# A change to a kernel

A Trainium2 kernel in raw Bass. Each change is traced through the code before it is run; then its result is given, and at the end why.

## The inputs

From the reference program:

~~~python
kernel_name = 'mk_cond_resid_d2_seqx_r4_bbf4a2'
~~~

The reference program's inputs, by name, type and shape:

~~~text
x: float32 [4, 512, 256]
cond_8: float32 [4, 8]
L0_cond_weight: float32 [8, 256, 256]
L0_cond_mask: float32 [256, 256]
L0_cond_bias: float32 [256]
L1_cond_skill_gate: float32 [8, 256, 1024]
L1_cond_skill_up: float32 [8, 256, 1024]
L1_cond_skill_down: float32 [8, 1024, 256]
L1_cond_shared_gate: float32 [256, 1024]
L1_cond_shared_up: float32 [256, 1024]
L1_cond_shared_down: float32 [1024, 256]
~~~

## The kernel

This version passes the check below.

~~~python
from contextlib import ExitStack
import concourse.bass as bass
from concourse import mybir
P = 128
F32 = mybir.dt.float32
F32R = mybir.dt.float32r
U32 = mybir.dt.uint32
ALU = mybir.AluOpType
ACT = mybir.ActivationFunctionType
AX_X = mybir.AxisListType.X
TOP_K = 2
SCALE = 1.0 / 12
LAG = 2
FINAL = 3
FIRST = 2
RAW_SLOTS = 8
RING = 8
H_SLOTS = LAG + 1
SPLIT_LEAD = 4
WARM_UP = 5
L0_STEP = 13
def build(nc, xT, cond, l0_w, l0_mask, experts, shared, outT):
    B, _, HH, T = xT.shape
    G = l0_w.shape[0]
    E, CHUNKS, _, WC = experts.shape
    D = HH * P
    L0C = HH * D
    GATE, UP, DOWN = 0, D, 2 * D
    STEPS = (1 + TOP_K) * CHUNKS
    ECH = TOP_K * CHUNKS
    OUT_PIECES = [(hh, slice(0, T)) for hh in range(HH - 1)] + [(HH - 1, slice(t, t + T // 2)) for t in (0, T // 2)]
    TOPPED = B
    ROUTED_SHIFTED = TOPPED + 1
    assert RAW_SLOTS == CHUNKS == RING and STEPS % 2 == 0 and STEPS % H_SLOTS == 0 and G == E == 8
    with ExitStack() as ctx:
        def sb(name, shape, dt=F32):
            return ctx.enter_context(nc.sbuf_tensor(name, shape, dt))
        def psum(name, shape):
            return ctx.enter_context(nc.psum_tensor(name, shape, F32))
        def sem(name):
            return ctx.enter_context(nc.semaphore(name))
        cond_row = sb("cond_row", [1, B * E])
        ones = sb("ones", [1, P])
        cond_all = sb("cond_all", [P, B, E])
        top = sb("top", [P, B, 8])
        top_idx = sb("top_idx", [P, B, 8], U32)
        shifted = sb("shifted", [P, B, 8])
        exps = sb("exps", [P, B, 8])
        exp_sum = sb("exp_sum", [P, B])
        exp_rsum = sb("exp_rsum", [P, B])
        probs = sb("probs", [P, B, 8])
        pair_sum = sb("pair_sum", [P, B])
        pair_rsum = sb("pair_rsum", [P, B])
        pair = sb("pair", [P, B, TOP_K])
        pair_rest = sb("pair_rest", [P, B, TOP_K])
        route_w = sb("route_w", [P, B * TOP_K])
        cond_cur = sb("cond_cur", [P, G])
        route_cur = sb("route_cur", [P, TOP_K])
        ident = sb("ident", [P, P])
        ident_r = sb("ident_r", [P, P], F32R)
        l0_raw = sb("l0_raw", [P, G, L0C])
        mask = sb("mask", [P, HH, D + 1])
        l0_acc = sb("l0_acc", [P, L0C])
        l0_hi = sb("l0_hi", [P, L0C], F32R)
        l0_lo = sb("l0_lo", [P, L0C], F32R)
        x_in = sb("x_in", [P, HH, T])
        x_hi = sb("x_hi", [P, HH, T], F32R)
        x_lo = sb("x_lo", [P, HH, T], F32R)
        x1 = sb("x1", [P, 2 * HH * T])
        x1_hi = sb("x1_hi", [P, 2 * HH * T], F32R)
        x1_lo = sb("x1_lo", [P, 2 * HH * T], F32R)
        raw = sb("raw", [P, RAW_SLOTS, WC])
        sh_hi = sb("sh_hi", [P, CHUNKS, WC], F32R)
        sh_lo = sb("sh_lo", [P, CHUNKS, WC], F32R)
        ex_hi = sb("ex_hi", [P, RING, WC], F32R)
        ex_lo = sb("ex_lo", [P, RING, WC], F32R)
        gelu = sb("gelu", [P, 2, T])
        h_hi = sb("h_hi", [P, H_SLOTS, T], F32R)
        h_lo = sb("h_lo", [P, H_SLOTS, T], F32R)
        out_sb = sb("out_sb", [P, HH, T])
        diag = out_sb[:].rearrange("p h t -> p (h t)").rearrange("p (g m) -> p g m", m=P)
        zeros = h_hi[:, H_SLOTS - 1]
        g_ps = psum("g_ps", [P, 2, T])
        u_ps = psum("u_ps", [P, 2, T])
        o_ps = psum("o_ps", [P, HH, T])
        l0_ps = psum("l0_ps", [P, HH, T])
        FINAL_PS = [l0_ps[:, 0], l0_ps[:, 1, 0:T // 2], g_ps[:, 0, 0:T // 2]]
        mix_ps = u_ps[:, 1, 0:D]
        idle_ps = g_ps[:, 1]
        cond_ps = l0_ps[:, 0, 0:B * E]
        zeroed = sem("zeroed")
        ident_done = sem("ident_done")
        ident_r_done = sem("ident_r_done")
        diag_done = sem("diag_done")
        mixed = sem("mixed")
        cond_in = sem("cond_in")
        cond_spread = sem("cond_spread")
        cond_ready = sem("cond_ready")
        ones_done = sem("ones_done")
        l0_in = [sem(f"l0_in{g}") for g in range(G)]
        mask_in = [sem(f"mask_in{oh}") for oh in range(HH)]
        x_loaded = [sem(f"x_loaded{hh}") for hh in range(HH)]
        raw_in = [sem(f"raw_in{i}") for i in range(RAW_SLOTS)]
        routed = sem("routed")
        indexed = sem("indexed")
        weighed = sem("weighed")
        exp_done = sem("exp_done")
        cond_picked = sem("cond_picked")
        route_picked = sem("route_picked")
        combined = sem("combined")
        masked = sem("masked")
        l0_hi_done = sem("l0_hi_done")
        l0_lo_done = sem("l0_lo_done")
        x_hi_done = sem("x_hi_done")
        x_lo_done = sem("x_lo_done")
        l0_done = sem("l0_done")
        x1_done = sem("x1_done")
        x1_hi_done = sem("x1_hi_done")
        x1_lo_done = sem("x1_lo_done")
        w_hi_done = sem("w_hi_done")
        w_lo_done = sem("w_lo_done")
        part_hi_done = sem("part_hi_done")
        part_lo_done = sem("part_lo_done")
        g_done = sem("g_done")
        u_done = sem("u_done")
        gelu_done = sem("gelu_done")
        h_done = sem("h_done")
        h_hi_done = sem("h_hi_done")
        h_lo_done = sem("h_lo_done")
        down_done = sem("down_done")
        sum0_done = sem("sum0_done")
        out_done = sem("out_done")
        last_out_done = sem("last_out_done")
        rest_done = sem("rest_done")
        final_done = sem("final_done")
        stored = sem("stored")
        def bias_of(oh):
            return mask[:, oh, D:D + 1]
        def x1_at(t, b, hh):
            at = (b % 2) * (HH * T) + hh * T
            return t[:, bass.ds(at, T)]
        block = ctx.enter_context(nc.Block())
        @block.sync
        def _(sp):
            def load_x_half(b, hh):
                sp.dma_start(x_in[:, hh], xT[bass.ds(b, 1), :, hh].rearrange("a p t -> (a p) t")).then_inc(x_loaded[hh], 16)
            def load_x(b):
                sp.wait_ge(x1_done, HH * b)
                for hh in range(HH):
                    load_x_half(b, hh)
            def load_l0(g):
                sp.dma_start(l0_raw[:, g], l0_w[g]).then_inc(l0_in[g], 16)
            def load_expert(b, j, e):
                sp.wait_ge(w_lo_done, ECH * b + CHUNKS + j - RAW_SLOTS + 1)
                src = experts[bass.ds(e, 1), j % CHUNKS].rearrange("a p w -> (a p) w")
                sp.dma_start(raw[:, j % RAW_SLOTS], src).then_inc(raw_in[j % RAW_SLOTS], 16)
            def expert_of(b, k):
                return sp.value_load(top_idx[0:1, bass.ds(b, 1), k], min_val=0, max_val=E - 1)
            def batch(b, with_next):
                if with_next and not isinstance(b, int):
                    load_x(b + 1)
                e = expert_of(b, 1)
                for j in range(CHUNKS, ECH):
                    load_expert(b, j, e)
                if with_next:
                    e = expert_of(b + 1, 0)
                    for j in range(CHUNKS):
                        load_expert(b + 1, j, e)
                for i, (hh, tokens) in enumerate(OUT_PIECES):
                    if with_next:
                        sp.wait_ge(out_done, len(OUT_PIECES) * b + i + 2)
                    elif i != 1:
                        sp.wait_ge(last_out_done, i + 1)
                    if with_next or i != 1:
                        dst = outT[bass.ds(b, 1), :, hh, tokens].rearrange("a p t -> (a p) t")
                        sp.dma_start(dst, out_sb[:, hh, tokens]).then_inc(stored, 16)
            sp.sem_inc(stored, 1)
            for g in range(2):
                load_l0(g)
            load_x_half(0, 0)
            for g in range(2, 4):
                load_l0(g)
            load_x_half(0, 1)
            for g in range(4, G):
                load_l0(g)
            for oh in range(HH):
                sp.dma_start(mask[:, oh], l0_mask[oh]).then_inc(mask_in[oh], 16)
            for c in range(CHUNKS):
                sp.dma_start(raw[:, c % RAW_SLOTS], shared[c]).then_inc(raw_in[c % RAW_SLOTS], 16)
            load_x(1)
            sp.wait_ge(indexed, B)
            e = expert_of(0, 0)
            for j in range(CHUNKS):
                load_expert(0, j, e)
            batch(0, True)
            with sp.Fori(1, B - 1) as b:
                batch(b, True)
            batch(B - 1, False)
            sp.wait_ge(stored, 16 * len(OUT_PIECES) * B + 1)
        @block.tensor
        def _(pe):
            def mix_l0(g):
                pe.wait_ge(diag_done, g + 1)
                pe.wait_ge(l0_in[g], 16)
                mm = pe.matmul(mix_ps, diag[:, g], l0_raw[:, g, D:2 * D], start=(g == 0), stop=(g == G - 1))
                if g == G - 1:
                    mm.then_inc(mixed, 1)
            def pass_x():
                pe.wait_ge(ident_r_done, 1)
                for hh in range(HH):
                    pe.wait_ge(x_hi_done, hh + 1)
                    pe.matmul(l0_ps[:, hh], ident_r[:], x_hi[:, hh], start=True, stop=False)
                    pe.wait_ge(x_lo_done, hh + 1)
                    pe.matmul(l0_ps[:, hh], ident_r[:], x_lo[:, hh], start=False, stop=False)
            def first_layer_0():
                for oh in range(HH):
                    pe.wait_ge(l0_hi_done, oh + 1)
                    for x in (x_hi, x_lo):
                        for th in range(HH):
                            at = oh * D + th * P
                            pe.matmul(l0_ps[:, oh], l0_hi[:, at:at + P], x[:, th], start=False, stop=False)
                    pe.wait_ge(l0_lo_done, oh + 1)
                    for th in range(HH):
                        at = oh * D + th * P
                        mm = pe.matmul(l0_ps[:, oh], l0_lo[:, at:at + P], x_hi[:, th], start=False, stop=(th == HH - 1))
                    mm.then_inc(l0_done, 1)
            def first_layer(b):
                pe.wait_ge(x1_done, HH * b)
                for oh in range(HH):
                    for th in range(HH):
                        for w, w_done in ((l0_hi, l0_hi_done), (l0_lo, l0_lo_done)):
                            if th == 0:
                                pe.wait_ge(w_done, HH * b + oh + 1)
                            if oh == 0 and w is l0_hi:
                                pe.wait_ge(x_hi_done, HH * b + th + 1)
                            at = oh * D + th * P
                            pe.matmul(l0_ps[:, oh], w[:, at:at + P], x_hi[:, th], start=(th == 0 and w is l0_hi), stop=False)
                pe.wait_ge(x_lo_done, HH * b + HH)
                for oh in range(HH):
                    for th in range(HH):
                        at = oh * D + th * P
                        mm = pe.matmul(l0_ps[:, oh], l0_hi[:, at:at + P], x_lo[:, th], start=False, stop=(th == HH - 1))
                    mm.then_inc(l0_done, 1)
            def weights(s):
                if s < CHUNKS:
                    return sh_hi[:, s], sh_lo[:, s]
                return ex_hi[:, (s - CHUNKS) % RING], ex_lo[:, (s - CHUNKS) % RING]
            def gate_up(b, s):
                n = STEPS * b + s
                w_hi, w_lo = weights(s)
                by_parts = isinstance(b, int) and b == 0 and s < FIRST
                if by_parts:
                    pass
                elif s < CHUNKS:
                    pe.wait_ge(w_lo_done, s + 1)
                else:
                    pe.wait_ge(w_lo_done, ECH * b + s + 1)
                gate, up = (g_ps[:, s % 2], GATE), (u_ps[:, s % 2], UP)
                for hh in range(HH):
                    if s == 0:
                        pe.wait_ge(x1_hi_done, HH * b + hh + 1)
                    for (ps, off), free in ((gate, gelu_done), (up, h_lo_done)):
                        if hh == 0 and (not isinstance(n, int) or n >= 2):
                            pe.wait_ge(free, n - 1)
                        at = off + hh * P
                        for w in (w_hi, w_lo):
                            if by_parts and hh == 0:
                                pe.wait_ge(part_hi_done if w is w_hi else part_lo_done, 2 * s + (off == UP) + 1)
                            pe.matmul(ps, w[:, at:at + P], x1_at(x1_hi, b, hh), start=(hh == 0 and w is w_hi), stop=False)
                for (ps, off), done in ((gate, g_done), (up, u_done)):
                    for hh in range(HH):
                        if s == 0 and off == GATE:
                            pe.wait_ge(x1_lo_done, HH * b + hh + 1)
                        at = off + hh * P
                        mm = pe.matmul(ps, w_hi[:, at:at + P], x1_at(x1_lo, b, hh), start=False, stop=(hh == HH - 1))
                    mm.then_inc(done, 1)
            def down(b, s):
                n = STEPS * b + s
                w_hi, w_lo = weights(s)
                pe.wait_ge(h_lo_done, n + 1)
                if s == 0:
                    pe.wait_ge(out_done, len(OUT_PIECES) * b + 1)
                closes = isinstance(b, int) and b == B - 1 and s == STEPS - FINAL - 1
                for oh in range(HH):
                    at = DOWN + oh * P
                    for i, (w, x) in enumerate(((w_hi, h_hi), (w_hi, h_lo), (w_lo, h_hi))):
                        mm = pe.matmul(o_ps[:, oh], w[:, at:at + P], x[:, s % H_SLOTS], start=(s == 0 and i == 0), stop=((closes or s == STEPS - 1) and i == 2))
                    if s == STEPS - 1 and oh == 0:
                        mm.then_inc(sum0_done, 1)
                mm.then_inc(down_done, 1)
            def final_down(s):
                w_hi, w_lo = weights(s)
                pe.wait_ge(h_lo_done, STEPS * (B - 1) + s + 1)
                if s == STEPS - FINAL:
                    pe.wait_ge(gelu_done, STEPS * B - 1)
                for ps, (oh, tokens) in zip(FINAL_PS, OUT_PIECES):
                    at = DOWN + oh * P
                    for i, (w, x) in enumerate(((w_hi, h_hi), (w_hi, h_lo), (w_lo, h_hi))):
                        mm = pe.matmul(ps, w[:, at:at + P], x[:, s % H_SLOTS, tokens], start=(s == STEPS - FINAL and i == 0), stop=(s == STEPS - 1 and i == 2))
                    if s == STEPS - 1:
                        mm.then_inc(final_done, 1)
            def batch(b, with_next):
                for s in range(STEPS):
                    if s + LAG < STEPS:
                        gate_up(b, s + LAG)
                    elif with_next:
                        gate_up(b + 1, s + LAG - STEPS)
                    if with_next or s < STEPS - FINAL:
                        down(b, s)
                    else:
                        final_down(s)
                    if with_next and s == L0_STEP:
                        first_layer(b + 1)
            def keep_warm(count):
                for _ in range(count):
                    pe.matmul(idle_ps, zeros[:, 0:P], zeros, start=True, stop=True)
            def spread_cond():
                pe.wait_ge(ones_done, 1)
                pe.wait_ge(cond_in, 16)
                pe.matmul(cond_ps, ones[:], cond_row[:], start=True, stop=True).then_inc(cond_spread, 1)
            pe.wait_ge(zeroed, 1)
            keep_warm(WARM_UP)
            spread_cond()
            keep_warm(2)
            for g in range(G):
                mix_l0(g)
                keep_warm(1)
            pass_x()
            first_layer_0()
            for s in range(LAG):
                gate_up(0, s)
            with pe.Fori(0, B - 1) as b:
                batch(b, True)
            batch(B - 1, False)
        @block.scalar
        def _(act):
            def split_x(b, hh):
                act.wait_ge(x_loaded[hh], 16 * b + 16)
                if hh == 0 and not isinstance(b, int):
                    act.wait_ge(l0_done, HH * b)
                act.copy(x_hi[:, hh], x_in[:, hh]).then_inc(x_hi_done, 1)
            def split_l0(b, oh):
                act.wait_ge(masked, HH * b + oh + 1)
                act.copy(l0_hi[:, oh * D:(oh + 1) * D], l0_acc[:, oh * D:(oh + 1) * D]).then_inc(l0_hi_done, 1)
            def split_x1(b, hh):
                act.wait_ge(x1_done, HH * b + hh + 1)
                act.copy(x1_at(x1_hi, b, hh), x1_at(x1, b, hh)).then_inc(x1_hi_done, 1)
            def split_shared(c):
                act.wait_ge(raw_in[c], 16)
                act.copy(sh_hi[:, c], raw[:, c]).then_inc(w_hi_done, 1)
            def split_part(c, off):
                act.wait_ge(raw_in[c], 16)
                act.copy(sh_hi[:, c, off:off + D], raw[:, c, off:off + D]).then_inc(w_hi_done if off == DOWN else part_hi_done, 1)
            def scale_ident(g):
                act.activation(diag[:, g], ident[:], ACT.Identity, scale=cond_all[:, 0, g:g + 1]).then_inc(diag_done, 1)
            def first_x1_hi(oh):
                act.wait_ge(l0_done, oh + 1)
                act.activation(x1_at(x1_hi, 0, oh), l0_ps[:, oh], ACT.Identity, bias=bias_of(oh)).then_inc(x1_hi_done, 1)
            def first_x1(oh):
                act.wait_ge(x1_lo_done, oh + 1)
                act.activation(x1_at(x1, 0, oh), l0_ps[:, oh], ACT.Identity, bias=bias_of(oh)).then_inc(x1_done, 1)
            def step(b, s):
                n = STEPS * b + s
                act.wait_ge(g_done, n + 1)
                act.activation(gelu[:, s % 2], g_ps[:, s % 2], ACT.Gelu_apprx_tanh).then_inc(gelu_done, 1)
                j = s - SPLIT_LEAD
                if isinstance(b, int) and b == 0 and FIRST + 1 + s < CHUNKS:
                    split_shared(FIRST + 1 + s)
                if 0 <= j < ECH:
                    act.wait_ge(raw_in[j % RAW_SLOTS], (CHUNKS // RAW_SLOTS + j // RAW_SLOTS + 1 + (ECH // RAW_SLOTS) * b) * 16)
                    act.wait_ge(down_done, STEPS * b + j + 1)
                    act.copy(ex_hi[:, j % RING], raw[:, j % RAW_SLOTS]).then_inc(w_hi_done, 1)
                act.wait_ge(h_done, n + 1)
                act.copy(h_hi[:, s % H_SLOTS], u_ps[:, s % 2]).then_inc(h_hi_done, 1)
            def batch(b, with_next):
                for s in range(STEPS):
                    step(b, s)
                    if with_next:
                        if s in (4, 5):
                            split_x(b + 1, s - 4)
                        if s in (9, 10):
                            split_l0(b + 1, s - 9)
                        if s in (L0_STEP + 2, L0_STEP + 3):
                            split_x1(b + 1, s - L0_STEP - 2)
            act.dma_start(cond_row[:], cond).then_inc(cond_in, 16)
            act.wait_ge(ident_done, 2)
            act.copy(ident_r[:], ident[:]).then_inc(ident_r_done, 1)
            act.wait_ge(cond_ready, 1)
            for g in range(2):
                scale_ident(g)
            act.wait_ge(routed, ROUTED_SHIFTED)
            act.activation(exps[:], shifted[:], ACT.Exp).then_inc(exp_done, 1)
            for g in range(2, G):
                scale_ident(g)
            split_x(0, 0)
            act.activation(gelu[:, 0, 0:8], shifted[:, 0], ACT.Gelu_apprx_tanh)
            split_x(0, 1)
            for oh in range(HH):
                split_l0(0, oh)
            split_part(0, GATE)
            split_part(0, UP)
            first_x1_hi(0)
            split_part(1, GATE)
            first_x1_hi(1)
            split_part(1, UP)
            split_part(0, DOWN)
            split_part(1, DOWN)
            for oh in range(HH):
                first_x1(oh)
            split_shared(FIRST)
            batch(0, True)
            with act.Fori(1, B - 1) as b:
                batch(b, True)
            batch(B - 1, False)
            hh, tokens = OUT_PIECES[1]
            act.wait_ge(last_out_done, 2)
            act.dma_start(outT[B - 1, :, hh, tokens], out_sb[:, hh, tokens]).then_inc(stored, 16)
        @block.vector
        def _(dve):
            def route_top():
                dve.wait_ge(cond_spread, 1)
                dve.tensor_copy(cond_all[:].rearrange("p b e -> p (b e)"), cond_ps).then_inc(cond_ready, 1)
                dve.wait_ge(cond_ready, 1)
                for b in range(B):
                    dve.max(top[:, b], cond_all[:, b]).then_inc(routed, 1)
                dve.wait_ge(routed, TOPPED)
                dve.tensor_tensor(shifted[:], top[:], top[:, :, 0:1].to_broadcast([P, B, 8]), ALU.subtract).then_inc(routed, 1)
            def route_index():
                for b in range(B):
                    dve.max_index(top_idx[:, b], top[:, b], cond_all[:, b]).then_inc(indexed, 1)
            def route_weigh(s):
                if s == 2:
                    dve.wait_ge(exp_done, 1)
                    dve.reduce_sum(exp_sum[:], exps[:], AX_X).then_inc(weighed, 1)
                    dve.wait_ge(weighed, 1)
                    dve.reciprocal(exp_rsum[:], exp_sum[:]).then_inc(weighed, 1)
                if s == 3:
                    dve.wait_ge(weighed, 2)
                    dve.tensor_tensor(probs[:], exps[:], exp_rsum[:].unsqueeze(2).to_broadcast([P, B, 8]), ALU.mult).then_inc(weighed, 1)
                    dve.wait_ge(weighed, 3)
                    dve.tensor_tensor(pair_sum[:], probs[:, :, 0], probs[:, :, 1], ALU.add).then_inc(weighed, 1)
                if s == 4:
                    dve.wait_ge(weighed, 4)
                    dve.reciprocal(pair_rsum[:], pair_sum[:]).then_inc(weighed, 1)
                    dve.wait_ge(weighed, 5)
                    dve.tensor_tensor(pair[:], probs[:, :, 0:TOP_K], pair_rsum[:].unsqueeze(2).to_broadcast([P, B, TOP_K]), ALU.mult).then_inc(weighed, 1)
                if s == 5:
                    dve.wait_ge(weighed, 6)
                    dve.tensor_scalar(pair_rest[:], pair[:], 1.0 - SCALE, None, ALU.mult).then_inc(weighed, 1)
                    dve.wait_ge(weighed, 7)
                    dve.scalar_tensor_tensor(route_w[:].rearrange("p (b k) -> p b k", k=TOP_K), pair[:], SCALE, pair_rest[:],
                                             ALU.mult, ALU.add).then_inc(weighed, 1)
            def pick_cond(b):
                dve.tensor_copy(cond_cur[:], cond_all[:].rearrange("p b e -> p (b e)")[:, bass.ds(b * G, G)]).then_inc(cond_picked, 1)
            def combine_0(g):
                dve.wait_ge(l0_in[g], 16)
                acc, w = half(l0_acc, 0), l0_raw[:, g, 0:D]
                if g == 0:
                    dve.tensor_scalar(acc, w, cond_all[:, 0, g:g + 1], None, ALU.mult).then_inc(combined, 1)
                else:
                    dve.wait_ge(combined, g)
                    dve.scalar_tensor_tensor(acc, w, cond_all[:, 0, g:g + 1], acc, ALU.mult, ALU.add).then_inc(combined, 1)
            def apply_mask_0(oh):
                dve.wait_ge(mask_in[oh], 16)
                if oh == 0:
                    dve.wait_ge(combined, G)
                    mix = half(l0_acc, 0)
                else:
                    dve.wait_ge(mixed, 1)
                    mix = mix_ps
                dve.tensor_tensor(half(l0_acc, oh), mix, mask[:, oh, 0:D], ALU.mult).then_inc(masked, 1)
            def first_x1_lo(oh):
                dve.wait_ge(x1_hi_done, oh + 1)
                dve.scalar_tensor_tensor(x1_at(x1_lo, 0, oh), l0_ps[:, oh], bias_of(oh), x1_at(x1_hi, 0, oh).bitcast(F32), ALU.add, ALU.subtract).then_inc(x1_lo_done, 1)
            def combine(b, g):
                if g == 0:
                    dve.wait_ge(cond_picked, b)
                for oh in range(HH):
                    acc, w = half(l0_acc, oh), l0_raw[:, g, oh * D:(oh + 1) * D]
                    if g == 0:
                        dve.tensor_scalar(acc, w, cond_cur[:, g:g + 1], None, ALU.mult).then_inc(combined, 1)
                    else:
                        dve.wait_ge(combined, HH * (G * (b - 1) + g - 1) + G + oh + 1)
                        dve.scalar_tensor_tensor(acc, w, cond_cur[:, g:g + 1], acc, ALU.mult, ALU.add).then_inc(combined, 1)
            def half(t, oh):
                return t[:, oh * D:(oh + 1) * D]
            def apply_mask(b, oh):
                dve.wait_ge(combined, HH * (G * (b - 1) + G - 1) + G + oh + 1)
                dve.tensor_tensor(half(l0_acc, oh), half(l0_acc, oh), mask[:, oh, 0:D], ALU.mult).then_inc(masked, 1)
            def split_l0(b, oh):
                dve.wait_ge(l0_hi_done, HH * b + oh + 1)
                dve.tensor_tensor(half(l0_lo, oh), half(l0_acc, oh), half(l0_hi, oh).bitcast(F32), ALU.subtract).then_inc(l0_lo_done, 1)
            def split_x(b, hh):
                dve.wait_ge(x_hi_done, HH * b + hh + 1)
                dve.tensor_tensor(x_lo[:, hh], x_in[:, hh], x_hi[:, hh].bitcast(F32), ALU.subtract).then_inc(x_lo_done, 1)
            def residual(b, oh):
                dve.wait_ge(l0_done, HH * b + oh + 1)
                dve.scalar_tensor_tensor(x1_at(x1, b, oh), l0_ps[:, oh], bias_of(oh), x_in[:, oh], ALU.add, ALU.add).then_inc(x1_done, 1)
            def split_x1(b, hh):
                dve.wait_ge(x1_hi_done, HH * b + hh + 1)
                dve.tensor_tensor(x1_at(x1_lo, b, hh), x1_at(x1, b, hh), x1_at(x1_hi, b, hh).bitcast(F32), ALU.subtract).then_inc(x1_lo_done, 1)
            def pick_route(b):
                dve.tensor_copy(route_cur[:], route_w[:, bass.ds(b * TOP_K, TOP_K)]).then_inc(route_picked, 1)
            def form_h(b, s):
                n = STEPS * b + s
                dve.wait_ge(gelu_done, n + 1)
                dve.wait_ge(u_done, n + 1)
                if s < CHUNKS:
                    dve.tensor_tensor(u_ps[:, s % 2], gelu[:, s % 2], u_ps[:, s % 2], ALU.mult).then_inc(h_done, 1)
                else:
                    if s == CHUNKS:
                        dve.wait_ge(route_picked, b + 1)
                    k = s // CHUNKS - 1
                    dve.scalar_tensor_tensor(u_ps[:, s % 2], gelu[:, s % 2], route_cur[:, k:k + 1], u_ps[:, s % 2], ALU.mult, ALU.mult).then_inc(h_done, 1)
            def split_h(b, s):
                n = STEPS * b + s
                dve.wait_ge(h_hi_done, n + 1)
                dve.tensor_tensor(h_lo[:, s % H_SLOTS], u_ps[:, s % 2], h_hi[:, s % H_SLOTS].bitcast(F32), ALU.subtract).then_inc(h_lo_done, 1)
            def store_ready(b):
                dve.wait_ge(stored, 16 * len(OUT_PIECES) * b + 1)
                dve.wait_ge(x1_done, HH * (b + 1))
                dve.wait_ge(sum0_done, b + 1)
                for i, (hh, tokens) in enumerate(OUT_PIECES):
                    if i == HH - 1:
                        dve.wait_ge(down_done, STEPS * b + STEPS)
                    x1_piece = x1[:, bass.ds((b % 2) * (HH * T) + hh * T + tokens.start, tokens.stop - tokens.start)]
                    dve.tensor_tensor(out_sb[:, hh, tokens], x1_piece, o_ps[:, hh, tokens], ALU.add).then_inc(out_done, 1)
            def add_rest():
                dve.wait_ge(stored, 16 * len(OUT_PIECES) * (B - 1) + 1)
                dve.wait_ge(x1_done, HH * B)
                dve.wait_ge(down_done, STEPS * B - FINAL)
                at = ((B - 1) % 2) * (HH * T)
                for hh in range(HH):
                    dve.tensor_tensor(out_sb[:, hh], x1[:, at + hh * T:at + (hh + 1) * T], o_ps[:, hh], ALU.add).then_inc(rest_done, 1)
            def add_final():
                for i, (ps, (hh, tokens)) in enumerate(zip(FINAL_PS, OUT_PIECES)):
                    dve.wait_ge(rest_done, hh + 1)
                    dve.wait_ge(final_done, i + 1)
                    dve.tensor_tensor(out_sb[:, hh, tokens], out_sb[:, hh, tokens], ps, ALU.add).then_inc(last_out_done, 1)
            def beside(b, s, with_next):
                if isinstance(b, int) and b == 0:
                    route_weigh(s)
                if s == CHUNKS - 1:
                    if isinstance(b, int) and b == 0:
                        dve.wait_ge(weighed, 8)
                    pick_route(b)
                if with_next:
                    if s == 1:
                        pick_cond(b + 1)
                        for g in range(2):
                            combine(b + 1, g)
                    if 2 <= s < G:
                        combine(b + 1, s)
                    if s == G:
                        for oh in range(HH):
                            apply_mask(b + 1, oh)
                    if s in (10, 11):
                        split_l0(b + 1, s - 10)
                        split_x(b + 1, s - 10)
                    if s in (L0_STEP + 2, L0_STEP + 3):
                        residual(b + 1, s - L0_STEP - 2)
                    if s in (L0_STEP + 4, L0_STEP + 5):
                        split_x1(b + 1, s - L0_STEP - 4)
            def batch(b, with_next):
                for s in range(1, STEPS):
                    if not with_next and s == STEPS - 1:
                        add_rest()
                    form_h(b, s)
                    beside(b, s, with_next)
                    split_h(b, s)
                if with_next:
                    form_h(b + 1, 0)
                    split_h(b + 1, 0)
                    store_ready(b)
                else:
                    add_final()
            dve.sem_inc(out_done, 1)
            route_top()
            for g in range(5):
                combine_0(g)
            split_x(0, 0)
            for g in range(5, G - 1):
                combine_0(g)
            split_x(0, 1)
            combine_0(G - 1)
            for oh in range(HH):
                apply_mask_0(oh)
            for oh in range(HH):
                split_l0(0, oh)
            for oh in range(HH):
                first_x1_lo(oh)
            route_index()
            form_h(0, 0)
            split_h(0, 0)
            batch(0, True)
            with dve.Fori(1, B - 1) as b:
                batch(b, True)
            batch(B - 1, False)
        @block.gpsimd
        def _(pool):
            def split_weights(hi_done, count, slot, hi, lo):
                pool.wait_ge(hi_done, count)
                pool.tensor_tensor(lo, raw[:, slot], hi.bitcast(F32), ALU.subtract).then_inc(w_lo_done, 1)
            def split_part(count, c, off):
                pool.wait_ge(part_hi_done, count)
                pool.tensor_tensor(sh_lo[:, c, off:off + D], raw[:, c, off:off + D], sh_hi[:, c, off:off + D].bitcast(F32), ALU.subtract).then_inc(part_lo_done, 1)
            def split_down(c):
                pool.wait_ge(w_hi_done, c + 1)
                pool.tensor_tensor(sh_lo[:, c, DOWN:DOWN + D], raw[:, c, DOWN:DOWN + D], sh_hi[:, c, DOWN:DOWN + D].bitcast(F32), ALU.subtract).then_inc(w_lo_done, 1)
            pool.memset(zeros.bitcast(U32), 0).then_inc(zeroed, 1)
            pool.memset(ones[:], 1.0).then_inc(ones_done, 1)
            pool.memset(ident[:], 1.0).then_inc(ident_done, 1)
            pool.wait_ge(ident_done, 1)
            pool.affine_select(ident[:], ident[:], [[-1, P]], ALU.is_equal, 0.0, base=0, channel_multiplier=1).then_inc(ident_done, 1)
            for c in range(FIRST):
                for i, off in enumerate((GATE, UP)):
                    split_part(2 * c + i + 1, c, off)
            for c in range(FIRST):
                split_down(c)
            for c in range(FIRST, CHUNKS):
                split_weights(w_hi_done, c + 1, c, sh_hi[:, c], sh_lo[:, c])
            with pool.Fori(0, B) as b:
                for j in range(ECH):
                    split_weights(w_hi_done, ECH * b + CHUNKS + j + 1, j % RAW_SLOTS, ex_hi[:, j % RING], ex_lo[:, j % RING])
def kernel(**inputs):
    import numpy as np
    import concourse.bacc as bacc
    from concourse.bass_utils import run_bass_kernel_spmd
    def pack(gate, up, down):
        E, H, I = gate.shape
        rows = lambda a: a.reshape(E, H // P, P, I // P, P).transpose(0, 3, 2, 1, 4).reshape(E, I // P, P, H)
        return np.concatenate([rows(gate), rows(up), down.reshape(E, I // P, P, H)], axis=-1)
    def by_halves(w):
        w = w.reshape(*w.shape[:-2], HH, P, HH, P)
        return np.moveaxis(w, (-1, -4, -2, -3), (-4, -3, -2, -1)).reshape(*w.shape[:-4], P, HH * D)
    a = {k: np.asarray(v) for k, v in inputs.items()}
    B, T, D = a["x"].shape
    G = a["L0_cond_weight"].shape[0]
    HH = D // P
    arrays = {
        "xT": a["x"].transpose(0, 2, 1).reshape(B, HH, P, T).transpose(0, 2, 1, 3),
        "cond": a["cond_8"].reshape(1, -1),
        "l0_w": by_halves(a["L0_cond_weight"]),
        "l0_mask": np.concatenate([by_halves(a["L0_cond_mask"]).reshape(P, HH, D).transpose(1, 0, 2),
                                   a["L0_cond_bias"].reshape(HH, P, 1)], axis=-1),
        "experts": pack(a["L1_cond_skill_gate"], a["L1_cond_skill_up"], a["L1_cond_skill_down"]),
        "shared": pack(a["L1_cond_shared_gate"][None], a["L1_cond_shared_up"][None], a["L1_cond_shared_down"][None])[0],
    }
    arrays = {k: np.ascontiguousarray(v) for k, v in arrays.items()}
    nc = bacc.Bacc("TRN2", target_bir_lowering=False, num_devices=1)
    args = [nc.dram_tensor(k, v.shape, mybir.dt.from_np(v.dtype), kind="ExternalInput").ap() for k, v in arrays.items()]
    outT = nc.dram_tensor("outT", (B, P, HH, T), F32, kind="ExternalOutput").ap()
    build(nc, *args, outT)
    r = run_bass_kernel_spmd(nc, [arrays], core_ids=[0])
    out = r.results[0]["outT"]
    return np.ascontiguousarray(out.transpose(0, 3, 2, 1).reshape(B, T, D))
~~~

## The check

Each version is built for the chip and then run in the instruction-level simulator with its race detector on. The run must end, and the outputs must be finite and agree with the reference within bounds. A version can fail by a data race, a semaphore race, a deadlock, NaN or inf, wrong values, a read of memory that it has not written, or a refusal by the build. The simulator fills memory that was never written with NaN and refuses most reads of bytes that still belong to an earlier tile.

## Change 1, to the kernel above

~~~diff
--- before.py
+++ after.py
@@ -12,7 +12,7 @@
 SCALE = 1.0 / 12
 LAG = 2
 FINAL = 3
-FIRST = 2
+FIRST = 3
 RAW_SLOTS = 8
 RING = 8
 H_SLOTS = LAG + 1
@@ -60,7 +60,7 @@
         ident_r = sb("ident_r", [P, P], F32R)
         l0_raw = sb("l0_raw", [P, G, L0C])
         mask = sb("mask", [P, HH, D + 1])
-        l0_acc = sb("l0_acc", [P, L0C])
+        l0_first = sb("l0_first", [P, L0C])
         l0_hi = sb("l0_hi", [P, L0C], F32R)
         l0_lo = sb("l0_lo", [P, L0C], F32R)
         x_in = sb("x_in", [P, HH, T])
@@ -85,6 +85,7 @@
         o_ps = psum("o_ps", [P, HH, T])
         l0_ps = psum("l0_ps", [P, HH, T])
         FINAL_PS = [l0_ps[:, 0], l0_ps[:, 1, 0:T // 2], g_ps[:, 0, 0:T // 2]]
+        l0_acc = l0_ps[:, 0]
         mix_ps = u_ps[:, 1, 0:D]
         idle_ps = g_ps[:, 1]
         cond_ps = l0_ps[:, 0, 0:B * E]
@@ -145,7 +146,11 @@
             def load_x_half(b, hh):
                 sp.dma_start(x_in[:, hh], xT[bass.ds(b, 1), :, hh].rearrange("a p t -> (a p) t")).then_inc(x_loaded[hh], 16)
             def load_x(b):
-                sp.wait_ge(x1_done, HH * b)
+                if isinstance(b, int) and b == 1:
+                    sp.wait_ge(x_hi_done, HH)
+                    sp.wait_ge(x_lo_done, HH)
+                else:
+                    sp.wait_ge(x1_done, HH * b)
                 for hh in range(HH):
                     load_x_half(b, hh)
             def load_l0(g):
@@ -225,12 +230,11 @@
                         mm = pe.matmul(l0_ps[:, oh], l0_lo[:, at:at + P], x_hi[:, th], start=False, stop=(th == HH - 1))
                     mm.then_inc(l0_done, 1)
             def first_layer(b):
-                pe.wait_ge(x1_done, HH * b)
+                pe.wait_ge(l0_hi_done, HH * b + HH)
+                pe.wait_ge(l0_lo_done, HH * b + HH)
                 for oh in range(HH):
                     for th in range(HH):
-                        for w, w_done in ((l0_hi, l0_hi_done), (l0_lo, l0_lo_done)):
-                            if th == 0:
-                                pe.wait_ge(w_done, HH * b + oh + 1)
+                        for w in (l0_hi, l0_lo):
                             if oh == 0 and w is l0_hi:
                                 pe.wait_ge(x_hi_done, HH * b + th + 1)
                             at = oh * D + th * P
@@ -278,6 +282,8 @@
                 n = STEPS * b + s
                 w_hi, w_lo = weights(s)
                 pe.wait_ge(h_lo_done, n + 1)
+                if isinstance(b, int) and b == 0 and s < FIRST:
+                    pe.wait_ge(w_lo_done, s + 1)
                 if s == 0:
                     pe.wait_ge(out_done, len(OUT_PIECES) * b + 1)
                 closes = isinstance(b, int) and b == B - 1 and s == STEPS - FINAL - 1
@@ -323,9 +329,11 @@
             spread_cond()
             keep_warm(2)
             for g in range(G):
+                if g == G - 2:
+                    pass_x()
                 mix_l0(g)
-                keep_warm(1)
-            pass_x()
+                if g < G // 2:
+                    keep_warm(1)
             first_layer_0()
             for s in range(LAG):
                 gate_up(0, s)
@@ -339,9 +347,12 @@
                 if hh == 0 and not isinstance(b, int):
                     act.wait_ge(l0_done, HH * b)
                 act.copy(x_hi[:, hh], x_in[:, hh]).then_inc(x_hi_done, 1)
-            def split_l0(b, oh):
-                act.wait_ge(masked, HH * b + oh + 1)
-                act.copy(l0_hi[:, oh * D:(oh + 1) * D], l0_acc[:, oh * D:(oh + 1) * D]).then_inc(l0_hi_done, 1)
+            def split_l0_0(oh):
+                act.wait_ge(masked, oh + 1)
+                act.copy(l0_hi[:, oh * D:(oh + 1) * D], l0_first[:, oh * D:(oh + 1) * D]).then_inc(l0_hi_done, 1)
+            def split_l0(b):
+                act.wait_ge(masked, HH * b + HH)
+                act.copy(l0_hi[:], l0_acc).then_inc(l0_hi_done, HH)
             def split_x1(b, hh):
                 act.wait_ge(x1_done, HH * b + hh + 1)
                 act.copy(x1_at(x1_hi, b, hh), x1_at(x1, b, hh)).then_inc(x1_hi_done, 1)
@@ -364,22 +375,27 @@
                 act.wait_ge(g_done, n + 1)
                 act.activation(gelu[:, s % 2], g_ps[:, s % 2], ACT.Gelu_apprx_tanh).then_inc(gelu_done, 1)
                 j = s - SPLIT_LEAD
-                if isinstance(b, int) and b == 0 and FIRST + 1 + s < CHUNKS:
-                    split_shared(FIRST + 1 + s)
+                early = isinstance(b, int) and b == 0
+                if early and s == 0:
+                    split_part(FIRST - 1, DOWN)
                 if 0 <= j < ECH:
                     act.wait_ge(raw_in[j % RAW_SLOTS], (CHUNKS // RAW_SLOTS + j // RAW_SLOTS + 1 + (ECH // RAW_SLOTS) * b) * 16)
                     act.wait_ge(down_done, STEPS * b + j + 1)
                     act.copy(ex_hi[:, j % RING], raw[:, j % RAW_SLOTS]).then_inc(w_hi_done, 1)
                 act.wait_ge(h_done, n + 1)
                 act.copy(h_hi[:, s % H_SLOTS], u_ps[:, s % 2]).then_inc(h_hi_done, 1)
+                if early and s < HH:
+                    first_x1(s)
+                if early and FIRST + s < CHUNKS:
+                    split_shared(FIRST + s)
             def batch(b, with_next):
                 for s in range(STEPS):
                     step(b, s)
                     if with_next:
                         if s in (4, 5):
                             split_x(b + 1, s - 4)
-                        if s in (9, 10):
-                            split_l0(b + 1, s - 9)
+                        if s == L0_STEP - 2:
+                            split_l0(b + 1)
                         if s in (L0_STEP + 2, L0_STEP + 3):
                             split_x1(b + 1, s - L0_STEP - 2)
             act.dma_start(cond_row[:], cond).then_inc(cond_in, 16)
@@ -392,22 +408,21 @@
             act.activation(exps[:], shifted[:], ACT.Exp).then_inc(exp_done, 1)
             for g in range(2, G):
                 scale_ident(g)
-            split_x(0, 0)
+            for hh in range(HH):
+                split_x(0, hh)
             act.activation(gelu[:, 0, 0:8], shifted[:, 0], ACT.Gelu_apprx_tanh)
-            split_x(0, 1)
             for oh in range(HH):
-                split_l0(0, oh)
+                split_l0_0(oh)
             split_part(0, GATE)
             split_part(0, UP)
             first_x1_hi(0)
             split_part(1, GATE)
             first_x1_hi(1)
             split_part(1, UP)
-            split_part(0, DOWN)
-            split_part(1, DOWN)
-            for oh in range(HH):
-                first_x1(oh)
-            split_shared(FIRST)
+            split_part(2, GATE)
+            split_part(2, UP)
+            for c in range(FIRST - 1):
+                split_part(c, DOWN)
             batch(0, True)
             with act.Fori(1, B - 1) as b:
                 batch(b, True)
@@ -429,22 +444,22 @@
                 for b in range(B):
                     dve.max_index(top_idx[:, b], top[:, b], cond_all[:, b]).then_inc(indexed, 1)
             def route_weigh(s):
-                if s == 2:
+                if s == 3:
                     dve.wait_ge(exp_done, 1)
                     dve.reduce_sum(exp_sum[:], exps[:], AX_X).then_inc(weighed, 1)
                     dve.wait_ge(weighed, 1)
                     dve.reciprocal(exp_rsum[:], exp_sum[:]).then_inc(weighed, 1)
-                if s == 3:
+                if s == 4:
                     dve.wait_ge(weighed, 2)
                     dve.tensor_tensor(probs[:], exps[:], exp_rsum[:].unsqueeze(2).to_broadcast([P, B, 8]), ALU.mult).then_inc(weighed, 1)
                     dve.wait_ge(weighed, 3)
                     dve.tensor_tensor(pair_sum[:], probs[:, :, 0], probs[:, :, 1], ALU.add).then_inc(weighed, 1)
-                if s == 4:
+                if s == 5:
                     dve.wait_ge(weighed, 4)
                     dve.reciprocal(pair_rsum[:], pair_sum[:]).then_inc(weighed, 1)
                     dve.wait_ge(weighed, 5)
                     dve.tensor_tensor(pair[:], probs[:, :, 0:TOP_K], pair_rsum[:].unsqueeze(2).to_broadcast([P, B, TOP_K]), ALU.mult).then_inc(weighed, 1)
-                if s == 5:
+                if s == 6:
                     dve.wait_ge(weighed, 6)
                     dve.tensor_scalar(pair_rest[:], pair[:], 1.0 - SCALE, None, ALU.mult).then_inc(weighed, 1)
                     dve.wait_ge(weighed, 7)
@@ -452,9 +467,11 @@
                                              ALU.mult, ALU.add).then_inc(weighed, 1)
             def pick_cond(b):
                 dve.tensor_copy(cond_cur[:], cond_all[:].rearrange("p b e -> p (b e)")[:, bass.ds(b * G, G)]).then_inc(cond_picked, 1)
+            def half(t, oh):
+                return t[:, oh * D:(oh + 1) * D]
             def combine_0(g):
                 dve.wait_ge(l0_in[g], 16)
-                acc, w = half(l0_acc, 0), l0_raw[:, g, 0:D]
+                acc, w = half(l0_first, 0), l0_raw[:, g, 0:D]
                 if g == 0:
                     dve.tensor_scalar(acc, w, cond_all[:, 0, g:g + 1], None, ALU.mult).then_inc(combined, 1)
                 else:
@@ -464,32 +481,32 @@
                 dve.wait_ge(mask_in[oh], 16)
                 if oh == 0:
                     dve.wait_ge(combined, G)
-                    mix = half(l0_acc, 0)
+                    mix = half(l0_first, 0)
                 else:
                     dve.wait_ge(mixed, 1)
                     mix = mix_ps
-                dve.tensor_tensor(half(l0_acc, oh), mix, mask[:, oh, 0:D], ALU.mult).then_inc(masked, 1)
+                dve.tensor_tensor(half(l0_first, oh), mix, mask[:, oh, 0:D], ALU.mult).then_inc(masked, 1)
+            def split_l0_0(oh):
+                dve.wait_ge(l0_hi_done, oh + 1)
+                dve.tensor_tensor(half(l0_lo, oh), half(l0_first, oh), half(l0_hi, oh).bitcast(F32), ALU.subtract).then_inc(l0_lo_done, 1)
             def first_x1_lo(oh):
                 dve.wait_ge(x1_hi_done, oh + 1)
                 dve.scalar_tensor_tensor(x1_at(x1_lo, 0, oh), l0_ps[:, oh], bias_of(oh), x1_at(x1_hi, 0, oh).bitcast(F32), ALU.add, ALU.subtract).then_inc(x1_lo_done, 1)
             def combine(b, g):
                 if g == 0:
                     dve.wait_ge(cond_picked, b)
-                for oh in range(HH):
-                    acc, w = half(l0_acc, oh), l0_raw[:, g, oh * D:(oh + 1) * D]
-                    if g == 0:
-                        dve.tensor_scalar(acc, w, cond_cur[:, g:g + 1], None, ALU.mult).then_inc(combined, 1)
-                    else:
-                        dve.wait_ge(combined, HH * (G * (b - 1) + g - 1) + G + oh + 1)
-                        dve.scalar_tensor_tensor(acc, w, cond_cur[:, g:g + 1], acc, ALU.mult, ALU.add).then_inc(combined, 1)
-            def half(t, oh):
-                return t[:, oh * D:(oh + 1) * D]
-            def apply_mask(b, oh):
-                dve.wait_ge(combined, HH * (G * (b - 1) + G - 1) + G + oh + 1)
-                dve.tensor_tensor(half(l0_acc, oh), half(l0_acc, oh), mask[:, oh, 0:D], ALU.mult).then_inc(masked, 1)
-            def split_l0(b, oh):
-                dve.wait_ge(l0_hi_done, HH * b + oh + 1)
-                dve.tensor_tensor(half(l0_lo, oh), half(l0_acc, oh), half(l0_hi, oh).bitcast(F32), ALU.subtract).then_inc(l0_lo_done, 1)
+                    dve.wait_ge(x1_done, HH * b)
+                    dve.tensor_scalar(l0_acc, l0_raw[:, g], cond_cur[:, g:g + 1], None, ALU.mult).then_inc(combined, 1)
+                else:
+                    dve.wait_ge(combined, G * b + g)
+                    dve.scalar_tensor_tensor(l0_acc, l0_raw[:, g], cond_cur[:, g:g + 1], l0_acc, ALU.mult, ALU.add).then_inc(combined, 1)
+            def apply_mask(b):
+                dve.wait_ge(combined, G * b + G)
+                acc = l0_acc.rearrange("p (o d) -> p o d", o=HH)
+                dve.tensor_tensor(acc, acc, mask[:, :, 0:D], ALU.mult).then_inc(masked, HH)
+            def split_l0(b):
+                dve.wait_ge(l0_hi_done, HH * b + HH)
+                dve.tensor_tensor(l0_lo[:], l0_acc, l0_hi[:].bitcast(F32), ALU.subtract).then_inc(l0_lo_done, HH)
             def split_x(b, hh):
                 dve.wait_ge(x_hi_done, HH * b + hh + 1)
                 dve.tensor_tensor(x_lo[:, hh], x_in[:, hh], x_hi[:, hh].bitcast(F32), ALU.subtract).then_inc(x_lo_done, 1)
@@ -547,16 +564,14 @@
                 if with_next:
                     if s == 1:
                         pick_cond(b + 1)
-                        for g in range(2):
-                            combine(b + 1, g)
-                    if 2 <= s < G:
-                        combine(b + 1, s)
-                    if s == G:
-                        for oh in range(HH):
-                            apply_mask(b + 1, oh)
-                    if s in (10, 11):
-                        split_l0(b + 1, s - 10)
-                        split_x(b + 1, s - 10)
+                    if 2 <= s < 2 + G:
+                        combine(b + 1, s - 2)
+                    if s == L0_STEP - 3:
+                        apply_mask(b + 1)
+                    if s == L0_STEP - 1:
+                        split_l0(b + 1)
+                    if s in (L0_STEP - 2, L0_STEP):
+                        split_x(b + 1, (s - L0_STEP + 2) // 2)
                     if s in (L0_STEP + 2, L0_STEP + 3):
                         residual(b + 1, s - L0_STEP - 2)
                     if s in (L0_STEP + 4, L0_STEP + 5):
@@ -579,14 +594,14 @@
             for g in range(5):
                 combine_0(g)
             split_x(0, 0)
-            for g in range(5, G - 1):
+            combine_0(5)
+            split_x(0, 1)
+            for g in range(6, G):
                 combine_0(g)
-            split_x(0, 1)
-            combine_0(G - 1)
             for oh in range(HH):
                 apply_mask_0(oh)
             for oh in range(HH):
-                split_l0(0, oh)
+                split_l0_0(oh)
             for oh in range(HH):
                 first_x1_lo(oh)
             route_index()
~~~

### Trace

1. Diff inventory, in order.
   - `FIRST` goes 2→3, which alters `split_part`, `split_down` and `by_parts`.
   - The SBUF `l0_acc` is renamed `l0_first`. `l0_acc` now aliases PSUM `l0_ps[:, 0]`.
   - `load_x(1)` waits on `x_hi_done` and `x_lo_done` instead of `x1_done`.
   - `first_layer` swaps its `x1_done` wait for full `l0_hi_done`/`l0_lo_done` waits.
   - `down` gains a `w_lo_done` wait.
   - `pass_x` moves before the mix of g=6, with fewer `keep_warm` calls.
   - ACT gets `split_l0_0` and a whole-width `split_l0` incrementing by HH.
   - In `step`, the shared splits and `first_x1` move to the end, and chunk 2's DOWN part moves to s=0. The prologue order also changes.
   - DVE: `route_weigh` is shifted by one step, `combine`/`apply_mask`/`split_l0` become whole-width, and their places in `beside` move. The prologue order of `split_x` changes.

2. Shapes. Eight banks are shared by four tensors of two slots each, so T=512 and HH=2, giving D=256, L0C=512 and WC=768. `l0_ps[:, 0]` is [P, 512] fp32, one bank, matching `l0_raw[:, g]` and `l0_hi[:]`. The view `"p (o d) -> p o d"` matches `mask[:, :, 0:D]`, [P,2,256].

3. Operands. `combine`, `apply_mask` and `split_l0` each have one PSUM tensor input and one SBUF input. The Trainium skill's PSUM page allows a VectorE instruction at most one PSUM tensor input, and writes there are 4-byte. These are legal. The increments by HH=2 are unusual: the Trainium skill's overview says compute semaphores step by 1. No printed builder line refuses 2, so this stays a small risk.

4. Is bank 0 of `l0_ps` free when `combine(1,0)` writes it? DVE reaches it at s=2 and waits `x1_done >= 2`. ACT issues `first_x1(0)` and `first_x1(1)` at the ends of steps 0 and 1, needing `x1_lo_done` 1 and 2 from the DVE prologue and h_done 1 and 2, all earlier on DVE. There is no cycle, and the last readers of the bank are finished. For b=2 the wait is 4, met by both residuals of batch 1.

5. `combined` counts: the prologue gives 8. `combine(1,0)` makes 9, and g=1 waits for 8+1=9. g=7 waits for 15 and the mask for 16. For b=2, g=1 waits for 17. `masked` goes 2→4 and ACT waits for 4; `l0_hi_done` 4 admits DVE, and `l0_lo_done` 4 admits PE. `first_layer` lost its direct `x1_done` wait, but the chain combine→masked→hi→lo starts with that wait, so bank 1 is covered as well.

6. `load_x(1)`: batch 0 never reads `x_in` in a residual, since `pass_x` puts x into `l0_ps`. Its only readers are the ACT copies and the DVE subtracts, both waited for. Later loads keep `x1_done`.

7. `pass_x` before g=6: could it overwrite `cond_ps` before DVE copies it? Mix 0 already waited `diag_done`, which follows `cond_ready`. `mix_ps` lies in a `u_ps` bank, so its open group is untouched. DVE's x splits need no PE result, so no deadlock arises.

8. Part counters. ACT issues (0,G),(0,U),(1,G),(1,U),(2,G),(2,U), giving 1..6; Pool waits for 2c+i+1, also 1..6. PE's prologue runs only s=0,1 by parts. In `pe.Fori(0, B - 1)` b is not an int, so `gate_up(b,2)` waits `w_lo_done >= 3`. That needs `split_part(2,DOWN)` in ACT step 0, which needs only `g_done` 1. The new wait in `down` is not emitted inside that loop, but the gate_up wait precedes down 0 and covers chunks 0..2.

9. Now `w_hi_done`, whose counts Pool maps to chunks. ACT is in order. Prologue: DOWN 0 →1, DOWN 1 →2. Step 0: DOWN 2 →3, then at its end `split_shared(3)` →4. Step 1: chunk 4 →5. Step 2: chunk 5 →6. Step 3: chunk 6 →7 (j=-1, so no expert split).

10. Step 4: j = 4-4 = 0, so `if 0 <= j < ECH` runs first. It waits `raw_in[0] >= 32` and `down_done >= 1`, copies `ex_hi[:, 0]` and increments `w_hi_done` →8. Only afterwards, past the `h_done` wait and h_hi copy, does `if early and FIRST + s < CHUNKS` run `split_shared(7)` →9. In the old code `FIRST + 1 + s` = 7 ran before the expert split, so 8 meant chunk 7.

11. Can the expert copy be blocked until chunk 7 is done? The load of expert 0 waits `w_lo_done >= 8+0-8+1 = 1`, long met, so `raw_in[0]` reaches 32. `down_done` 1 comes from PE down 0, gated by `w_lo_done` 3. Nothing there needs chunk 7, so count 8 is reached with chunk 7 unsplit on every schedule.

12. Pool for c=7 issues `split_weights(w_hi_done, 8, 7, sh_hi[:, 7], sh_lo[:, 7])`. At 8 it is released and reads `raw[:, 7]` and `sh_hi[:, 7]`. The write of `sh_hi[:, 7]` is a later ACT instruction with no edge to that read. The first wait on `raw_in[7]` is in `split_shared(7)`, and Pool waits on no `raw_in` itself. An unordered pair results.

13. Which symptom comes first? By timing, Pool probably reads `sh_hi[:, 7]` before it is written, which would be NaN fill. ACT's write of `sh_hi[:, 7]` then conflicts with that read. That is a race for the detector. All increments of `w_hi_done` come from one in-order engine, so it is not a semaphore race.

14. The remaining places: Pool's first expert split waits 9, which is now chunk 7's increment, with expert 0 already copied; that is harmless. `route_weigh` ends at s=6, before the `weighed` 8 wait at s=7. The x splits at s=11 and 13 precede PE's completion of `first_layer`; DVE needs no result of that layer before s=15. No cycle.

15. Forecast: the swapped order of expert 0 and shared chunk 7 in step 4 is certain on every schedule and leaves Pool's chunk 7 subtraction unordered with ACT's copy and with the DMA. A data race is expected first; uninitialised or NaN data is the nearest alternative label.

Verdict before the run: it fails with a data race (chance of passing: 4 in 100).

### Result

The version failed with a data race.

~~~text
RaceCondition: Single-core race (core 0)
WRITE(sh_hi) without proper synchronization with prior op READ(sh_hi) which is Pool instruction #23, but this WRITE is only synchronized with Pool instructions through #20.
Prior Instruction I-3157 :  PL TensorTensor wait:S[w_hi_done]>=8 out=[dt.float32r@sh_lo_set+5376:[[6144, 128], [1, 768]]] in=[dt.float32@raw_set+5376:[[6144, 128], [1, 768]], dt.float32@sh_hi_set+5376:[[6144, 128], [1, 768]]] op=AluOpType.subtract  update:S[w_lo_done]++1
Current Instruction I-1916 : ACT TensorCopy wait:S[raw_in7]>=16 out=[dt.float32r@sh_hi_set+5376:[[6144, 128], [1, 768]]] in=[dt.float32@raw_set+5376:[[6144, 128], [1, 768]]]  update:S[w_hi_done]++1
~~~

## Trying a fix

Steps 10 to 12 found it. The Pool read waiting for `w_hi_done` 8 and the ACT write waiting for `raw_in7` 16 are chunk 7's subtraction and copy. The shared split must precede the expert split; moving it inside `step` restores Pool's counts and keeps `first_x1` last.

~~~diff
--- before.py
+++ after.py
@@ -379,4 +379,6 @@
                 if early and s == 0:
                     split_part(FIRST - 1, DOWN)
+                if early and FIRST + s < CHUNKS:
+                    split_shared(FIRST + s)
                 if 0 <= j < ECH:
                     act.wait_ge(raw_in[j % RAW_SLOTS], (CHUNKS // RAW_SLOTS + j // RAW_SLOTS + 1 + (ECH // RAW_SLOTS) * b) * 16)
@@ -387,6 +389,4 @@
                 if early and s < HH:
                     first_x1(s)
-                if early and FIRST + s < CHUNKS:
-                    split_shared(FIRST + s)
             def batch(b, with_next):
                 for s in range(STEPS):
~~~

Chunks 3 to 7 now raise `w_hi_done` to 4 through 8, and expert 0 raises it to 9, as Pool expects. The moved wait needs only the unconditional load of `raw[:, 7]`, so no cycle arises. Chunk 2's DOWN part still comes first. The remaining risk is a hidden fault in the whole-width PSUM mix or its increments of `HH`; their counts and bank handovers recount cleanly. Chance of passing: 90 in 100.

The patched version passed the check.

The run confirms that the build, the race detector and the values now accept the version (the patched version was not run on a chip). The patch cures the fault: count 8 again follows chunk 7's copy. It gives up one part of the change, the shared splits at the end of `step`, although only chunk 7 had to move. It adds no wait. The wait for `w_lo_done` in `down` remains dead code.

## Why change 1 failed

`w_hi_done` is a bare count: Pool takes count c+1 to mean chunk c, so ACT's program order is the only thing that gives a count its buffer. The rule comes from the code.

Before the change, `split_shared(FIRST + 1 + s)` ran ahead of the expert copy in step 4, so the last shared chunk kept its count.

A chip could be harmed (not run). Pool can compute `sh_lo[:, 7]` from stale bytes, and `gate_up(0, 7)` then reads that `sh_lo[:, 7]`. Its read of `sh_hi[:, 7]` is still ordered, because it also waits for `gelu_done` 6, which ACT raises in step 5, after its copy of chunk 7. The copy itself is not safe, though: SP's `load_expert(0, 7, e)` waits for `w_lo_done` 8, which Pool now raises without waiting for that copy, so expert 7 can overwrite `raw[:, 7]` before ACT has read it. The engine independence is stated by the Trainium skill's overview.

The trace in hindsight. The forecast of a data race was right. Step 10 decided it; steps 9, 11 and 12 support it.

Step 7 is false where it says "DVE's x splits need no PE result". They wait on `x_hi_done`, and ACT's `split_x` sits behind `cond_ready`, which needs PE's `cond_spread`. PE issues that matmul before `pass_x`, so there is still no deadlock.

The forecast's second pair, the DMA into `raw[:, 7]` against Pool, is not named by the message. It is ordered all the same: count 8 follows ACT's wait for `raw_in[0]` 32, raised by a later load from SP over the same engines, and each engine's increment lands only after its earlier writes. Step 12 misses a pair: the load of expert 7 into `raw[:, 7]` is also unordered with ACT's read of that slot. The patched version closes this pair as well, because `w_lo_done` 8 now follows ACT's copy of chunk 7.

The message agrees with step 13's timing, since it has Pool's read prior to ACT's write. Step 13's reason rules out a semaphore race on `w_hi_done` only. The patched version settles step 3's doubt for the build and simulator only. Step 3 is also loose in giving every `combine` a PSUM tensor input: for g = 0 the `tensor_scalar` reads only `l0_raw` and its scalar and writes PSUM, which is legal too.

To carry over. When a change moves one series of increments relative to another on a shared counting semaphore, list the new sequence and check that each consumer's count still names the buffer it reads, especially where an early chunk series meets the steady one.
